# A change to a kernel

A Trainium2 kernel in raw Bass. Each change is traced through the code before it is run; then its result is given, and at the end why.

## The inputs

The reference program's inputs, by name, type and shape:

~~~text
x: float32 [8, 256, 128]
cond_64: float32 [8, 64]
mask_BxS_bf1: bool [8, 256]
L0_cond_g_norm: float32 [128]
L0_cond_Wq: float32 [128, 1024]
L0_cond_Wkv: float32 [128, 128]
L0_cond_q_scale: float32 [64]
L0_cond_k_scale: float32 [64]
L0_cond_null_attn_bias: float32 [16]
L0_cond_w0: float32 [1, 128]
L0_cond_b0: float32 [128]
L0_cond_g0: float32 [128]
L0_cond_w1: float32 [128, 128]
L0_cond_b1: float32 [128]
L0_cond_g1: float32 [128]
L0_cond_w2: float32 [128, 16]
L0_cond_b2: float32 [16]
L0_cond_Wout: float32 [1024, 128]
L0_cond_g_out: float32 [128]
L0_ffn_clip_x: float32 [1]
L0_ffn_clip_down: float32 [1]
L0_ffn_w_gate: float32 [352, 128]
L0_ffn_w_up: float32 [352, 128]
L0_ffn_w_down: float32 [128, 352]
~~~

## The kernel

This version passes the check below. Parts that the changes do not touch are left out, as marked.

~~~python
from contextlib import ExitStack
import concourse.bass as bass
from concourse import mybir
F32 = mybir.dt.float32
F32R = mybir.dt.float32r
BF16 = mybir.dt.bfloat16
I8 = mybir.dt.int8
I32 = mybir.dt.int32
U8 = mybir.dt.uint8
U16 = mybir.dt.uint16
ALU = mybir.AluOpType
ACT = mybir.ActivationFunctionType
AX = mybir.AxisListType
P = 128
B, N, C = 8, 256, 128
H, D = 16, 64
HP = H // 2
I = 352
# ... lines 19 to 24 left out
NEG = -1.0e38
KEYS1 = N + 2
# ... lines 27 to 30 left out
GB = 4
# ... lines 32 to 34 left out
        self.at = at
# ... lines 36 to 42 left out
        self.made = c + 1 if 4 <= c + 1 < GB * B else None
# ... lines 44 to 52 left out
def heads(at):
    b, h = at // GB, at % GB * GH
    return [(b * H + h + i, b % 2, h + i) for i in range(GH)]
# ... lines 56 to 58 left out
LOOP = GB * B - 2
def over_groups(group):
    for at in range(LOOP):
        group(Group(at))
def build(nc, x, cond, mask, g_norm, Wq, Wkv, q_scale, k_scale, null_bias, w0, b0, g0, w1, b1, g1, w2, b2,
          Wout, g_out, clip_x, clip_down, w_gate, w_up, w_down, out):
    table_dram = nc.dram_tensor("relative_table", [H, TABW], F32, kind="Internal")
    with ExitStack() as ctx:
        def sb(name, shape, dt=F32):
            return ctx.enter_context(nc.sbuf_tensor(name, shape, dt))
        def sem(name):
            return ctx.enter_context(nc.semaphore(name))
        prob = sb("prob", [P, 2, H, KEYS])
        early = prob[:, 1, :, :].rearrange("p h k -> p (h k)")
        wq = early[:, 0:H * D]
        xT0 = early[:, H * D + 4 * C:H * D + 4 * C + N]
        hidn = early[:, H * D:H * D + 2 * C].rearrange("p (t c) -> p t c", t=2)
        late = prob[:, 0, :, :].rearrange("p h k -> p (h k)")
        wrow = late[:, 0:3 * IT * P].rearrange("p (k t c) -> p k t c", k=3, t=IT)
        ident = sb("ident", [P, P])
        identb = sb("identb", [P, P], BF16)
        neghalf = sb("neghalf", [P, 16])
        X = sb("X", [P, 2 * B, C])
        gcol = sb("gcol", [P, 1])
        wqh = sb("wqh", [P, H * D], F32R)
        wql = sb("wql", [P, H * D], F32R)
        wkv = sb("wkv", [P, 2 * D])
# ... lines 86 to 103 stand in the diff
        sel = sb("sel", [P, 2])
        mask_u = sb("mask_u", [1, B * N], U8)
        mask_min = sb("mask_min", [1, 1], I32)
        mrow = sb("mrow", [1, B, KEYS1 + KEYS0], BF16)
        ones_row = sb("ones_row", [1, P], BF16)
        bias = sb("bias", [P, H, BW])
        w1s = sb("w1s", [P, C])
        w2s = sb("w2s", [P, H])
        b2c = sb("b2c", [H, 1])
        hidT = sb("hidT", [P, N])
        table = sb("table", [H, TABW])
# ... lines 115 to 143 left out
        qn = sb("qn", [P, 8, D])
        qT = [sb(f"qT{i}", [P, HP, N]) for i in range(2)]
        score = sb("score", [P, 4, KEYS])
        negmax = sb("negmax", [P, 2, H, 2])
        rowsum = sb("rowsum", [P, 2, H, 2])
        rrow = sb("rrow", [P, 2, H, 2])
        pT = sb("pT", [P, 4, 3 * P])
        pTe = sb("pTe", [P, 4, 3 * P])
        oT = sb("oT", [P, 2, HP, N])
        pnT = sb("pnT", [P, P])
        ost = sb("ost", [P, 2, 6])
        omv = sb("omv", [P, 2, 2])
        ors = sb("ors", [P, 2])
# ... lines 157 to 162 stand in the diff
        asc = sb("asc", [P, 2])
        ainv = sb("ainv", [P, 2])
        spare_o = oT[:, :, :, :].rearrange("p a k n -> p (a k n)")
        words = B * N // 4
# ... lines 167 to 172 left out
        table_load = sb("table_load", [P, 3])
# ... lines 174 to 184 left out
        bank = [two[:, i, :] for two in (front, back) for i in range(2)]
        bank += [psum(f"bank{i}", 1)[:, 0, :] for i in range(4, 8)]
        score_ps = bank[0:4]
        val_ps, q_ps, qT_ps, misc = bank[4:8]
        front_tails, back_tails = front[:, :, 3 * P:4 * P], back[:, :, 3 * P:4 * P]
        def halves(ps):
            return ps[:, 0:N].rearrange("p (t c) -> p t c", t=2)
        def y_turned(m):
            return front_tails if m < B - 2 else halves(qT_ps)
        def null_out(m):
            return (bank[3][:, 3 * P:4 * P] if m < B - 1 else qT_ps[:, 0:P])[0:2 * H, :]
        def y_out(t):
            return misc[:, t * P:t * P + P]
        gate_ps, up_ps, down_ps = bank[0:3], bank[3:6], bank[6:8]
# ... lines 199 to 205 stand in the diff
        table_pad, table_out, stored = sem("table_pad"), sem("table_out"), sem("stored")
# ... lines 207 to 213 stand in the diff
        mask_ready = sem("mask_ready")
        mlp_made, mlp_stat, mlp_aggr, mlp_eps, mlp_rstd, mlp_norm, mlp_t, mlp_a = (sem(n) for n in (
            "mlp_made", "mlp_stat", "mlp_aggr", "mlp_eps", "mlp_rstd", "mlp_norm", "mlp_t", "mlp_a"))
        table_ready = sem("table_ready")
        null_v, null_a = sem("null_v"), sem("null_a")
        null_column, null_zero = sem("null_column"), sem("null_zero")
        w_v, w_t, w_a = sem("w_v"), sem("w_t"), sem("w_a")
        ffn_w = sem("ffn_w")
        x_stat, x_aggr, x_eps, x_rstd, x_norm = (sem(n) for n in ("x_stat", "x_aggr", "x_eps", "x_rstd", "x_norm"))
        xT_done, xT_ready, xT_low, kv_done, kv_ready = (sem(n) for n in (
            "xT_done", "xT_ready", "xT_low", "kv_done", "kv_ready"))
        w_pad, unull_done, unull_ready, vnull_ready, sig_exp = (sem(n) for n in (
            "w_pad", "unull_done", "unull_ready", "vnull_ready", "sig_exp"))
        wq_high, wq_low, ld_w1 = sem("wq_high"), sem("wq_low"), sem("ld_w1")
        k_n2, k_clamp, k_rk, kz_ready, kT_done, kT_ready = (sem(n) for n in (
            "k_n2", "k_clamp", "k_rk", "kz_ready", "kT_done", "kT_ready"))
        q_done, q_sq, q_n2, q_clamp, q_rq, q_norm, qT_done, qT_ready = (sem(n) for n in (
            "q_done", "q_sq", "q_n2", "q_clamp", "q_rq", "q_norm", "qT_done", "qT_ready"))
        s_done, scored, exped, inverted, normed = (sem(n) for n in (
            "s_done", "scored", "exped", "inverted", "normed"))
        pT_done, pT_ready, o_done, oT_ready = (sem(n) for n in ("pT_done", "pT_ready", "o_done", "oT_ready"))
        pTe_ready = sem("pTe_ready")
        n_done, n_ready, y_done, y_stat, y_aggr, y_eps, y_rstd, y_norm, yT_done, yT_ready, y_max = (sem(n) for n in (
            "n_done", "n_ready", "y_done", "y_stat", "y_aggr", "y_eps", "y_rstd", "y_norm", "yT_done", "yT_ready",
            "y_max"))
        f_v, spread, xq_ready, gu_done, gate_ready, h_ready, hmax_ready, hq_ready, down_done = (
            sem(n) for n in ("f_v", "spread", "xq_ready", "gu_done", "gate_ready", "h_ready", "hmax_ready",
                             "hq_ready", "down_done"))
# ... lines 242 to 248 stand in the diff
        x_dram = x.rearrange("b (t p) c -> p (b t) c", p=P)
        out_dram = out.rearrange("b (t p) c -> p (b t) c", p=P)
        def row(v):
# ... lines 252 to 254 left out
        def line(v):
            return v.rearrange("(a c) -> a c", a=1)
        block = ctx.enter_context(nc.Block())
        @block.sync
        def _(sp):
            sp.dma_start(X[:, 0:2, :], x_dram[:, 0:2, :]).then_inc(ld_x0, 16)
            for dst, src in ((gcol[:, :], col(g_norm)), (wkv[:, :], Wkv)):
                sp.dma_start(dst, src).then_inc(ld_kv, 16)
            sp.dma_start(mask_u[:, :], mask.rearrange("(a b) n -> a (b n)", a=1)).then_inc(ld_mask, 16)
            sp.dma_start(wq[:, :], Wq).then_inc(ld_wq, 16)
            for dst, src in ((qs_row, line(q_scale)), (ks_row, line(k_scale)), (cond_row, line(cond[0])),
                             (null_row, line(null_bias))):
                sp.dma_start(dst, src).then_inc(ld_keys, 16)
            for dst, src in ((w2s[:, :], w2), (b2c[:, :], col(b2))):
                sp.dma_start(dst, src).then_inc(ld_w2, 16)
# ... lines 270 to 282 left out
            for dst, src in ((gout[:, :], col(g_out)),
                             (clips[:, 0:1], row(clip_x)), (clips[:, 1:2], row(clip_down))):
                sp.dma_start(dst, src).then_inc(ld_misc, 16)
            sp.wait_ge(w_pad, 2)
            for dst, src in ((wrow[:, 0, 0:IT - 1, :], w_gate[0:(IT - 1) * P, :].rearrange("(t p) c -> p t c", p=P)),
# ... lines 288 to 291 left out
                sp.dma_start(dst, src).then_inc(ld_ffn, 16)
# ... lines 293 to 300 left out
        def _(pool):
            pool.memset(ident[:, :], 0.0).then_inc(consts, 1)
            pool.memset(neghalf[:, :], -0.5).then_inc(consts, 1)
            pool.iota(pos_i[:, :], pattern=[[1, N]], base=0, channel_multiplier=0).then_inc(iota_done, 1)
# ... lines 305 to 312 stand in the diff
            pool.memset(vnull[:, :, :], 0.0).then_inc(consts, 1)
            pool.memset(unull[:, :, :], 0.0).then_inc(null_zero, 1)
            pool.memset(pnT[:, :], 0.0).then_inc(null_zero, 1)
            def power(src, dst, n, width, before, clamped, done, eps):
                before()
                if eps:
                    pool.tensor_scalar(src, src, EPS, 1.0, ALU.add, ALU.mult).then_inc(clamped, 1)
                else:
                    pool.tensor_scalar(src, src, 1e-24, None, ALU.max).then_inc(clamped, 1)
                pool.wait_ge(clamped, n + 1)
                pool.tensor_tensor(dst, src, neghalf[:, 0:width], ALU.pow).then_inc(done, 1)
            def x_power(n):
                power(mv[:, :, 1], rstd[:, :], n, 2, lambda: held(pool, x_aggr, 2 * (n + 1), pool_passed),
                      x_eps, x_rstd, True)
# ... lines 327 to 332 left out
            def y_power(m):
                power(omv[:, :, 1], ors[:, :], m, 2, lambda: held(pool, y_aggr, 2 * (m + 1), pool_passed),
                      y_eps, y_rstd, True)
# ... lines 336 to 343 stand in the diff
            power(kn2[:, :], rk[:, :], 0, 3, lambda: held(pool, k_n2, 2, pool_passed), k_clamp, k_rk, False)
            q_power(1, 1)
            pool.wait_ge(keys_ready, 1)
            pool.tensor_copy(bias[:, :, 0:1], nb.unsqueeze(2)).then_inc(null_column, 1)
            q_power(2, 2)
            x_power(1)
            q_power(3, 3)
            def normalise(pair):
                held(pool, inverted, pair[0][0] // 2 + 1, pool_passed)
                for _, par, h in pair:
                    for t, cols in ((1, slice(0, KEYS1)), (0, slice(KEYS1, KEYS1 + KEYS0))):
                        pool.tensor_scalar(prob[:, par, h, cols], prob[:, par, h, cols], rrow[:, par, h, t:t + 1],
                                           1.0, ALU.mult, ALU.mult).then_inc(normed, 1)
            def group(s):
                if s.turned is not None:
                    normalise(heads(s.turned)[2:4])
                if s.at == 2:
                    x_power(2)
                if s.g == 1 and s.prev is not None:
                    y_power(s.prev)
                if s.made is not None:
                    q_power(s.made, s.made % 4)
                if s.g == 3 and s.b + 3 < B:
# ... lines 367 to 377 stand in the diff
                    normalise(heads(at)[0:2])
                    normalise(heads(at)[2:4] if at == LOOP else heads(at)[2:3])
                y_power(B - 1)
            over_groups(group)
            ending()
            pool.wait_ge(f_v, 2)
            pool.tensor_scalar(sgu[:, :, :], wsc[:, 0:2, :], asc[:, 0:1], 1.0, ALU.mult, ALU.mult).then_inc(sgu_ready, 1)
            for k in range(4):
                pool.wait_ge(last_ready, 2 * (k + 1))
                pool.tensor_tensor(hT[:, IT - 1, 512 * k:512 * k + 512], last_gate[:, k % 2, :], last_up[:, k % 2, :],
                                   ALU.mult).then_inc(last_done, 1)
            pool.wait_ge(scaled, 2)
# ... lines 390 to 401 stand in the diff
                    act.wait_ge(xT_low, n - 1)
                act.copy(halves(xTh[n % 2]), ps).then_inc(xT_ready, 1)
                act.copy(halves(xTr), ps[:, ::-1, ::-1]).then_inc(xT_ready, 1)
            def kv_evac(n, ps):
                act.wait_ge(kv_done, n + 1)
                act.copy(kv[:, :, :], ps).then_inc(kv_ready, 1)
            def v_copy(n):
                if n > 1:
                    act.wait_ge(o_done, GB * (n - 1))
                act.wait_ge(kv_ready, n + 1)
                act.copy(val[n % 2][:, :, :], kv[:, :, D:2 * D]).then_inc(v_ready, 1)
            def kT_evac(n, ps):
                act.wait_ge(kT_done, n + 1)
                act.copy(kT[n % 2][:, :].rearrange("p (b k) -> p b k", b=2)[:, :, 1:P + 1], ps).then_inc(kT_ready, 1)
            def yT_evac(m):
                act.wait_ge(yT_done, m + 1)
                if m == B - 1:
                    act.wait_ge(raw_max, 1)
                act.activation(halves(yT[:, m * N:m * N + N]), y_turned(m), ACT.Copy,
                               scale=gout[:, 0:1]).then_inc(yT_ready, 1)
            def q_square(c, ps):
                act.wait_ge(q_done, c + 1)
                act.wait_ge(q_n2, c) if c > 0 else None
# ... lines 425 to 457 stand in the diff
            mask_v = mask_u[:, :].rearrange("p (b n) -> p b n", b=B)[:, :, ::-1].rearrange("p b (t k) -> p b t k", t=2)
            act.activation(keys1, mask_v, ACT.Copy, scale=-NEG, bias=NEG).then_inc(mask_ready, 1)
            act.wait_ge(ld_v, 16 * 2)
            act.wait_ge(consts, 6)
            for a in range(2):
                for t in range(2):
                    dst = vnull[a * D:a * D + D, :, :].rearrange("p k h -> p (k h)")[:, 2 * a + t::2 * H + 4]
                    act.copy(dst, vcol[a * D:a * D + D, 0:1].broadcast_to([D, HP])).then_inc(vnull_ready, 1)
            def exponent(head):
                g, par, h = head
                for t, cols in ((1, slice(0, KEYS1)), (0, slice(KEYS1, KEYS1 + KEYS0))):
# ... lines 469 to 472 left out
            def pT_evac(at, i):
# ... lines 474 to 477 left out
                act.copy(pT[:, h % 4, :], bank[i][:, 0:3 * P]).then_inc(pT_ready, 1)
# ... lines 479 to 485 left out
            def group(s):
# ... lines 487 to 513 left out
                if s.first and s.g == 1:
# ... lines 515 to 517 left out
                    for t in range(2):
                        act.activation(unull[0:2 * H, t, :], misc[0:2 * H, 0:C], ACT.Copy,
                                       scale=sel[0:2 * H, t:t + 1]).then_inc(unull_ready, 1)
# ... lines 521 to 548 left out
            for k in range(4):
                for f in range(IT):
# ... lines 551 to 554 left out
                    if f < IT - 1:
                        if n > 1:
                            act.wait_ge(h_ready, n - 1)
                        act.activation(gate[:, n % 2, :], gate_ps[f][:, :], ACT.Silu,
                                       scale=sgu[:, 0, f:f + 1]).then_inc(gate_ready, 1)
                    else:
                        if k > 1:
                            act.wait_ge(last_done, k - 1)
                        if k < 2:
                            cols = slice(512 * (k + 2), 512 * (k + 2) + 512)
                            act.wait_ge(x8, k + 3)
                            act.copy(xqb[:, cols], xq[:, cols]).then_inc(xq_ready, 1)
                        act.activation(last_gate[:, k % 2, :], gate_ps[f][:, :], ACT.Silu,
                                       scale=sgu[:, 0, f:f + 1]).then_inc(last_ready, 1)
                        act.activation(last_up[:, k % 2, :], up_ps[f][:, :], ACT.Copy,
                                       scale=sgu[:, 1, f:f + 1]).then_inc(last_ready, 1)
# ... lines 571 to 575 left out
        def _(pe):
            def xT_make(n, t, ps):
                if t == 0:
                    pe.wait_ge(x_norm, 2 * (n + 1))
                product = pe.transpose(ps[:, t, :], xn[:, t, :], ident[:, :])
                if t == 1:
                    product.then_inc(xT_done, 1)
# ... lines 583 to 602 left out
            def q_make(c, q, par, ps):
                pe.wait_ge(q_norm, c)
                for xx, ww in ((xTh, wqh), (xTh, wql), (xTl, wqh)):
                    last = pe.matmul(ps[:, :], xx[par][:, P * (q % 2):P * (q % 2) + P],
                                     ww[:, 512 * (q // 2):512 * (q // 2) + 512], start=xx is xTh and ww is wqh,
                                     stop=xx is xTl)
                last.then_inc(q_done, 1)
            def q_make_first(q):
                if q == 3:
                    pe.wait_ge(q_norm, 1)
                pe.matmul(q_ps0[q][:, :], xT0[:, P * (q % 2):P * (q % 2) + P],
                          wq[:, 512 * (q // 2):512 * (q // 2) + 512], start=True, stop=True).then_inc(q_done, 1)
            def qT_make(c):
# ... lines 616 to 618 left out
                for k in range(4):
                    head_pair = qn[:, 2 * k:2 * k + 2, :].rearrange("p a d -> p (a d)")
                    last = pe.transpose(qT_ps[:, k * P:k * P + P], head_pair, ident[:, :])
                last.then_inc(qT_done, 1)
            def keep_busy(count, ps):
                for _ in range(count):
                    pe.transpose(ps[:, 0:P], ident[:, :], ident[:, :])
            def mlp_turn(layer):
                pe.wait_ge(mlp_norm, 2 * (layer + 1))
                for t in range(2):
                    last = pe.transpose(bank[0][:, t * P:t * P + P], hidn[:, t, :], ident[:, :])
# ... lines 630 to 659 stand in the diff
            q_make_first(0)
            pe.wait_ge(wkv_ready, 1)
            for t in range(2):
                kv_make(0, t, halves(misc))
# ... lines 664 to 669 stand in the diff
            pe.wait_ge(ld_w2, 16 * 2)
            pe.wait_ge(mlp_a, 2)
            pe.matmul(bank[1][0:H, 0:N], w2s[:, :], hidT[:, :], start=True, stop=True).then_inc(mlp_made, 1)
# ... lines 673 to 675 left out
            keep_busy(4, idle)
            pe.wait_ge(kv_ready, 1)
            pe.wait_ge(kz_ready, 1)
            pe.transpose(misc[:, 2 * P:3 * P], kz[:, 2, :], ident[:, :])
            for t in range(2):
                kT_make(0, t, halves(misc))
# ... lines 682 to 688 left out
            def w_turn(k):
# ... lines 690 to 695 left out
                for t in range(IT):
                    last = pe.matmul(score_ps[k % 2][:, t * P:t * P + P], wintb[:, k, t, :], identb[:, :],
# ... lines 698 to 703 left out
            def null_output():
# ... lines 705 to 707 left out
                for k in range(HP):
                    last = pe.matmul(misc[0:2 * H, 0:C], vnull[:, k, :], wout[:, k, :], start=k == 0,
# ... lines 710 to 727 left out
            def y_null(m):
                pe.wait_ge(n_ready, m + 1)
                for t in range(2):
                    pe.matmul(y_out(t), pnT[:, :], unull[:, t, :], start=False, stop=True,
                              skip_group_check=True).then_inc(y_done, 1)
            def scores(s, pair, masked):
# ... lines 734 to 743 left out
                for t, at, c0 in ((1, 0, 0), (0, KEYS1, P + 1)):
                    for a in range(2):
                        rows = slice(a * D, a * D + D)
# ... lines 747 to 751 left out
            def values(at):
                m, g = at // GB, at % GB
                if g == 0:
                    pe.wait_ge(v_ready, m + 1)
                last_group = at == GB * B - 1
                turned = pTe if at == LOOP else pT
                ps = q_ps if last_group else val_ps
                if at > 0 and not last_group:
                    pe.wait_ge(oT_ready, at)
                for pair in range(2):
                    if at == LOOP:
                        pe.wait_ge(pTe_ready, 2 * pair + 2)
                    else:
                        pe.wait_ge(pT_ready, GH * (at - 1 if at > LOOP else at) + 2 * pair + 2)
                    for blk, c0, c1, i0 in ((1, 0, N, 0), (0, N, N + P, P)):
                        for a in range(2):
                            last = pe.matmul(ps[a * D:a * D + D, pair * N + i0:pair * N + N], val[m % 2][:, blk, :],
                                             turned[:, 2 * pair + a, c0:c1], start=blk == 1, stop=blk == 0,
                                             skip_group_check=True)
                last.then_inc(o_done, 1)
# ... lines 772 to 789 left out
            def turn(s, i):
                g, par, h = heads(s.turned)[i]
                if s.live:
                    pe.wait_ge(scored, 2 * (heads(s.at)[i][0] + 1))
                else:
                    pe.wait_ge(pTe_ready, i + 1)
                if g == H * B - 1:
                    pe.wait_ge(last_normed, 2)
                else:
                    pe.wait_ge(normed, 2 * g + 2)
                if i < 2:
                    low_make(s, i)
                if i == 3 and s.null is not None and s.live:
                    null_weights(s.null)
                for k, c0 in enumerate((KEYS1 + 1, P + 2, 1)):
                    product = pe.transpose(bank[i][:, k * P:k * P + P], prob[:, par, h, c0:c0 + P], ident[:, :])
                product.then_inc(pT_done, 1)
# ... lines 807 to 820 left out
            def ending(masked):
# ... lines 822 to 830 left out
                turn(s, 2)
                turn(s, 3)
# ... lines 833 to 836 left out
                turn(s, 0)
                turn(s, 1)
                values(LOOP - 1)
                turn(s, 2)
                turn(s, 3)
# ... lines 842 to 852 stand in the diff
                        y_products(at, pair)
                y_null(s.null)
                for k in range(3):
                    w_turn(k)
                down_scale_turn()
                keep_busy(8, q_ps)
            def group(s, masked):
                if s.at == 2:
                    first_scores(s, masked)
                    values(s.summed)
# ... lines 863 to 870 left out
                if s.at == 0:
                    for t in range(2):
                        xT_make(1, t, halves(misc))
# ... lines 874 to 879 left out
                    y_null(s.prev)
                if s.made is not None:
                    if s.made % 4 == 0:
# ... lines 883 to 888 stand in the diff
                    turn(s, 1)
                if s.quarter is not None:
                    qT_make(s.quarter)
                if s.turned is not None:
                    turn(s, 2)
                    turn(s, 3)
            def over_partitions(k):
                pe.wait_ge(f_v, 1 + 3 * k)
                pe.transpose(misc[:, 0:P], amax[:, k:k + 1].broadcast_to([P, P]), ident[:, :]).then_inc(spread, 1)
            def ffn():
# ... lines 899 to 916 left out
                for k in range(3):
# ... lines 918 to 920 left out
                    for j in range(4):
                        i0 = (4 * k + j) * P
                        for f in range(IT):
                            last = pe.matmul(down_ps[k % 2][:, j * P:j * P + P], hqb[:, f, i0:i0 + P], wT[:, 2, f, :],
# ... lines 925 to 944 left out
        def _(dve):
            def x_stats(n):
                for t in range(2):
                    dve.bn_stats(stat[:, t, :], X[:, 2 * n + t, :]).then_inc(x_stat, 1)
                held(dve, x_stat, 2 * (n + 1), dve_passed)
                for t in range(2):
                    dve.bn_aggr(mv[:, t, :], stat[:, t, :]).then_inc(x_aggr, 1)
            def x_normalise(n):
                dve.wait_ge(x_rstd, n + 1)
                dve.wait_ge(x_aggr, 2 * (n + 1))
                for t in range(2):
                    dve.tensor_scalar(xn[:, t, :], X[:, 2 * n + t, :], mv[:, t, 0:1], rstd[:, t:t + 1],
                                      ALU.subtract, ALU.mult).then_inc(x_norm, 1)
# ... lines 958 to 966 left out
            def k_scale_out(src, t):
                dst = kz[:, t, :].rearrange("p (a r) -> p a r", r=D)
                return dve.scalar_tensor_tensor(dst, src.unsqueeze(1).broadcast_to([P, 2, D]), rk[:, t:t + 1],
                                                qks.unsqueeze(1).broadcast_to([P, 2, D]), ALU.mult, ALU.mult)
            def k_normalise(n):
                dve.wait_ge(k_rk, n + 1)
                for t in range(2):
                    last = k_scale_out(kv[:, t, 0:D], t)
                last.then_inc(kz_ready, 1)
            def q_norm2(c, q):
                dve.wait_ge(q_sq, c + 1)
                dve.tensor_reduce(qn2[:, q, :], sq[:, :, :], AX.X, ALU.add).then_inc(q_n2, 1)
            def q_normalise(c, q, ps):
# ... lines 980 to 982 left out
                dve.tensor_tensor(qn[:, :, :], ps[:, :].rearrange("p (h d) -> p h d", d=D),
                                  rq[:, q, :].unsqueeze(2).broadcast_to([P, 8, D]), ALU.mult).then_inc(q_norm, 1)
            def qT_evac(c, q, par):
                dve.wait_ge(qT_done, c + 1)
                dve.tensor_copy(qT[par][:, 4 * (q // 2):4 * (q // 2) + 4, P * (q % 2):P * (q % 2) + P],
                                qT_ps[:, :].rearrange("p (k i) -> p k i", k=4)).then_inc(qT_ready, 1)
            def mlp_stats(layer):
                dve.wait_ge(mlp_made, layer + 1)
                for t in range(2):
                    dve.bn_stats(mst[:, t, :], hid_ps[:, t, :]).then_inc(mlp_stat, 1)
                held(dve, mlp_stat, 2 * (layer + 1), dve_passed)
                for t in range(2):
                    dve.bn_aggr(mmv[:, t, :], mst[:, t, :]).then_inc(mlp_aggr, 1)
            def mlp_normalise(layer):
                dve.wait_ge(mlp_rstd, layer + 1)
                dve.wait_ge(mlp_aggr, 2 * (layer + 1))
# ... lines 999 to 1022 stand in the diff
            dve.wait_ge(keys_ready, 1)
            dve.tensor_tensor_reduce(ksq[:, 2, :], condk, condk, 1.0, 0.0, ALU.mult, ALU.add,
                                     kn2[:, 2:3]).then_inc(null_v, 1)
            q_norm2(1, 1)
            dve.wait_ge(mlp_made, 3)
            dve.wait_ge(ld_w2, 16 * 2)
            dve.tensor_scalar(table[:, P - 1:TABW], bank[1][0:H, 0:N], b2c[:, 0:1], None,
                              ALU.add).then_inc(table_ready, 1)
            q_normalise(0, 0, q_ps0[0])
# ... lines 1032 to 1037 stand in the diff
            dve.wait_ge(ld_x, 16)
            x_stats(1)
# ... lines 1040 to 1052 stand in the diff
                    dve.wait_ge(ld_ffn, 16 * 5)
                    dve.tensor_reduce(wmax[:, 0:2, :], wrow[:, 0:2, :, :], AX.X, ALU.max,
                                      apply_absolute_value=True).then_inc(w_v, 1)
                if h == 1:
                    dve.tensor_reduce(wmax[:, 2, 0:1], wrow[:, 2, :, :].rearrange("p t c -> p (t c)"), AX.X, ALU.max,
                                      apply_absolute_value=True).then_inc(w_v, 1)
                    dve.wait_ge(w_v, 2)
                    dve.tensor_copy(wmax[:, 2, 1:IT], wmax[:, 2, 0:1].broadcast_to([P, IT - 1])).then_inc(ffn_w, 1)
                    dve.wait_ge(ffn_w, 1)
                    dve.tensor_scalar(wsc[:, :, :], wmax[:, :, :], 1.0 / QMAX, 1e-30, ALU.mult,
# ... lines 1063 to 1065 left out
                if h in (2, 3, 4):
                    k = h - 2
                    dve.wait_ge(ffn_w, 3)
                    dve.tensor_tensor(wint[:, k, :, :], wrow[:, k, :, :],
                                      winv[:, k, :].unsqueeze(2).broadcast_to([P, IT, P]), ALU.mult).then_inc(ffn_w, 1)
# ... lines 1071 to 1100 left out
            def y_normalise(m):
                dve.wait_ge(y_rstd, m + 1)
                for t in range(2):
                    dve.tensor_scalar(yn[:, t, :], y_out(t), omv[:, t, 0:1], ors[:, t:t + 1],
                                      ALU.subtract, ALU.mult).then_inc(y_norm, 1)
            def yT_absmax(m):
                dve.wait_ge(yT_ready, m + 1)
                dve.tensor_reduce(ymax[:, m:m + 1], yT[:, m * N:m * N + N], AX.X, ALU.max,
                                  apply_absolute_value=True).then_inc(y_max, 1)
# ... lines 1110 to 1114 left out
            def last_normalise():
                _, par, h = heads(GB * B - 1)[3]
                dve.wait_ge(inverted, 2 * GB * B)
                for t, cols in ((1, slice(0, KEYS1)), (0, slice(KEYS1, KEYS1 + KEYS0))):
                    dve.tensor_scalar(prob[:, par, h, cols], prob[:, par, h, cols], rrow[:, par, h, t:t + 1],
                                      None, ALU.mult).then_inc(last_normed, 1)
            def group(s):
                if s.g == 2 and s.prev is not None:
                    y_normalise(s.prev)
# ... lines 1124 to 1130 left out
                if s.first:
                    dve.wait_ge(ld_bias[s.g], 16 * 2)
                score_pair(heads(s.at)[0:2])
                if s.turned is not None:
# ... lines 1135 to 1145 stand in the diff
                    q_norm2(s.made, s.made % 4)
                if s.quarter > 2:
                    qT_evac(s.quarter, s.quarter % 4, s.quarter // 4 % 2)
                if s.at == 1:
                    x_stats(2)
                if s.at == 2:
                    x_normalise(2)
                if s.at == GB:
# ... lines 1154 to 1158 left out
                if s.g == 0 and s.prev is not None and s.b + 2 < B:
                    x_normalise(s.b + 2)
# ... lines 1161 to 1163 left out
                    xT_split_low(s.b + 2, s.b % 2)
                if s.g == 2 and s.b + 3 < B:
                    x_stats(s.b + 3)
            def pTe_copy(i):
# ... lines 1168 to 1177 stand in the diff
                score_pair(heads(LOOP + 1)[0:2])
                invert(heads(LOOP)[2:4])
                score_pair(heads(LOOP + 1)[2:4])
                pTe_copy(0)
                pTe_copy(1)
                invert(heads(LOOP + 1)[0:2])
                oT_copy(LOOP - 1)
                pTe_copy(2)
                pTe_copy(3)
                invert(heads(LOOP + 1)[2:4])
                last_normalise()
# ... lines 1189 to 1194 stand in the diff
                ffn_weights(3)
# ... lines 1196 to 1209 stand in the diff
                dve.tensor_reduce(gmax[:, k:k + 1], misc[:, 0:P], AX.X, ALU.max).then_inc(g_max, 1)
                dve.wait_ge(g_max, k + 1)
                dve.scalar_tensor_tensor(asc[:, k:k + 1], sig[:, k:k + 1], 1.0 / QMAX, gmax[:, k:k + 1], ALU.mult,
                                         ALU.mult).then_inc(f_v, 1)
                dve.wait_ge(f_v, 2 + 3 * k)
                dve.reciprocal(ainv[:, k:k + 1], asc[:, k:k + 1]).then_inc(f_v, 1)
                dve.wait_ge(f_v, 3 + 3 * k)
            def h_absmax(k, f):
                if f == IT - 1:
                    dve.wait_ge(last_done, k + 1)
                else:
                    dve.wait_ge(h_ready, k * (IT - 1) + f + 1)
# ... lines 1222 to 1228 stand in the diff
                if k == 3:
                    dve.wait_ge(yT_ready, B)
                dve.tensor_scalar(xq[:, cols], yT[:, cols], ainv[:, 0:1], None, ALU.mult).then_inc(x8, 1)
                if k < 2:
                    dve.wait_ge(x8, k + 1)
                    dve.tensor_copy(xqb[:, cols], xq[:, cols]).then_inc(xq_ready, 1)
            dve.wait_ge(sgu_ready, 1)
            for k in range(4):
                for f in range(IT - 1):
                    n = k * (IT - 1) + f
                    dve.wait_ge(gate_ready, n + 1)
                    dve.scalar_tensor_tensor(hT[:, f, 512 * k:512 * k + 512], up_ps[f][:, :], sgu[:, 1, f:f + 1],
                                             gate[:, n % 2, :], ALU.mult, ALU.mult).then_inc(h_ready, 1)
# ... lines 1242 to 1248 left out
            dve.tensor_reduce(amax[:, 1:2], hmax[:, :], AX.X, ALU.max).then_inc(f_v, 1)
            scales(1)
            def h_quantise(k):
                for f in range(IT):
                    cols = slice(512 * k, 512 * k + 512)
# ... lines 1254 to 1299 left out
~~~

## The check

Each version is built for the chip and then run in the instruction-level simulator with its race detector on. The run must end, and the outputs must be finite and agree with the reference within bounds. A version can fail by a data race, a semaphore race, a deadlock, NaN or inf, wrong values, a read of memory that it has not written, or a refusal by the build. The simulator fills memory that was never written with NaN and refuses most reads of bytes that still belong to an earlier tile. The race detector takes semaphore waits and drains, with what follows from them, as order. Queue order serves between TensorE's matmuls and transposes, except in the row-tile case below; on another engine it does not order a compute instruction's write after an earlier compute instruction's read, whatever the distance. It also counts as data races, when nothing orders them, two engines on one PSUM bank and 32-partition quadrant, reads included; two matmuls from different row tiles of one tiling mode into one bank and quadrant; and two Pool instructions in which different Q7 cores both read or both write the same 16 partitions, the cores being counted from each operand's start partition. A wait on an engine's compute instruction covers its earlier compute instructions. Most reads of SBUF or PSUM bytes last written under another tensor's name are refused, padding included.

## Change 1, to the kernel above

~~~diff
--- before.py
+++ after.py
@@ -86,18 +86,16 @@
         wout = sb("wout", [P, HP, C])
         gout = sb("gout", [P, 1])
         at = H * D + 4 * C + N
-        rows, at = early[0:1, at:at + 3 * C + 4 * D + H], at + 3 * C + 4 * D + H
+        rows, at = early[:, at:at + C], at + C
+        pos, at = early[:, at:at + N], at + N
+        pos_i, at = early[0:1, at:at + N].bitcast(I32), at + N
         ones, at = early[0:1, at:at + P], at + P
-        wb0, at = early[0:2, at:at + C], at + C
-        pos, at = early[0:2, at:at + N], at + N
-        pos_i = early[0:1, at:at + N].bitcast(I32)
-        g0_row, g1_row, b1_row = (rows[0:1, C * i:C * i + C] for i in range(3))
-        qs_row, ks_row, qks_row, cond_row = (rows[0:1, 3 * C + D * i:3 * C + D * i + D] for i in range(4))
-        null_row = rows[0:1, 3 * C + 4 * D:3 * C + 4 * D + H]
-        key_rows = rows[0:1, 3 * C + 2 * D:3 * C + 4 * D + H]
+        scales_row = early[0:1, at:at + 4 * D + H]
+        qs_row, ks_row, qks_row, cond_row = (scales_row[:, D * i:D * i + D] for i in range(4))
+        null_row, key_rows = scales_row[:, 4 * D:4 * D + H], scales_row[:, 2 * D:4 * D + H]
         spread_keys = sb("spread_keys", [P, 2 * D + H])
         qks, condk, nb = spread_keys[:, 0:D], spread_keys[:, D:2 * D], spread_keys[:, 2 * D:2 * D + H]
-        gcols = sb("gcols", [P, 2])
+        gcols = sb("gcols", [P, 5])
         vcol = sb("vcol", [P, 1])
         vnull = sb("vnull", [P, HP, 2 * H])
         unull = sb("unull", [P, 2, C])
@@ -157,6 +155,7 @@
         yn = sb("yn", [P, 2, C])
         yT = sb("yT", [P, B * N])
         ymax = sb("ymax", [P, B])
+        gabs = sb("gabs", [P, 1])
         yraw = sb("yraw", [P, 1])
         amax = sb("amax", [P, 2])
         gmax = sb("gmax", [P, 2])
@@ -199,7 +198,7 @@
         last_down_ps = bank[2:6]
         q_ps0 = [bank[i] for i in (5, 2, 4, 5)]
         hid_ps = bank[1][:, 0:N].rearrange("p (t c) -> p t c", t=2)
-        gcols_ps, keys_ps = qT_ps[:, 0:2], qT_ps[:, P:P + 2 * D + H]
+        gcols_ps, keys_ps = qT_ps[:, 0:P], qT_ps[:, P:P + 2 * D + H]
         ld_x0, ld_x, ld_kv, ld_wq, ld_keys, ld_mlp0, ld_g, ld_b1, ld_w2, ld_mask, ld_misc, ld_wout, ld_ffn = (
             sem(n) for n in ("ld_x0", "ld_x", "ld_kv", "ld_wq", "ld_keys", "ld_mlp0", "ld_g", "ld_b1", "ld_w2",
                              "ld_mask", "ld_misc", "ld_wout", "ld_ffn"))
@@ -207,7 +206,8 @@
         ld_v, sel_ready, min_ready = sem("ld_v"), sem("sel_ready"), sem("min_ready")
         ld_bias = [sem(f"ld_bias{k}") for k in range(4)]
         consts = sem("consts")
-        iota_done, pos_ready = sem("iota_done"), sem("pos_ready")
+        iota_done, pos_ready, rows_zero, ones_done = (sem(n) for n in (
+            "iota_done", "pos_ready", "rows_zero", "ones_done"))
         wkv_ready, qks_ready = sem("wkv_ready"), sem("qks_ready")
         gcols_done, gcols_ready, keys_done, keys_ready = (sem(n) for n in (
             "gcols_done", "gcols_ready", "keys_done", "keys_ready"))
@@ -242,7 +242,7 @@
         res_ready = [sem(f"res_ready{k}") for k in range(3)]
         res_last, sig_ready, last_normed = sem("res_last"), sem("sig_ready"), sem("last_normed")
         g_max, sgu_ready, raw_max = sem("g_max"), sem("sgu_ready"), sem("raw_max")
-        ident_b = sem("ident_b")
+        ident_b, gabs_ready = sem("ident_b"), sem("gabs_ready")
         dve_passed, pool_passed = sem("dve_passed"), sem("pool_passed")
         x8, h8, last_ready, last_done, scaled, v_ready = (sem(n) for n in (
             "x8", "h8", "last_ready", "last_done", "scaled", "v_ready"))
@@ -305,8 +305,7 @@
             pool.wait_ge(consts, 2)
             pool.affine_select(out=ident[:, :], in_=ident[:, :], compare_op=ALU.not_equal, fill=1.0, base=0,
                                pattern=[[-1, P]], channel_multiplier=1).then_inc(consts, 1)
-            pool.memset(pos[:, :], 1.0).then_inc(iota_done, 1)
-            pool.memset(ones[:, :], 1.0).then_inc(iota_done, 1)
+            pool.memset(ones[:, :], 1.0).then_inc(ones_done, 1)
             pool.memset(bias[:, :, P + 1:P + 2], NEG).then_inc(consts, 1)
             pool.memset(table[:, 0:P - 1], NEG).then_inc(table_pad, 1)
             pool.memset(mrow[:, :, 0:KEYS1 + 1:P + 1], 0.0).then_inc(consts, 1)
@@ -336,8 +335,8 @@
             def mlp_power(layer):
                 power(mmv[:, :, 1], mrs[:, :], layer, 2, lambda: held(pool, mlp_aggr, 2 * (layer + 1), pool_passed),
                       mlp_eps, mlp_rstd, True)
+            x_power(0)
             mlp_power(0)
-            x_power(0)
             mlp_power(1)
             q_power(0, 0)
             pool.wait_ge(null_v, 1)
@@ -367,11 +366,11 @@
                     x_power(s.b + 3)
                 if s.kv is not None:
                     k_power(s.kv)
-                normalise(heads(s.at)[0:2])
-                if s.b == B - 1 and s.g == 1:
+                if s.b == B - 1 and s.g == 0:
                     pool.wait_ge(n_done, s.b)
                     pool.memset(wrow[:, 0:2, IT - 1, :], 0.0).then_inc(w_pad, 1)
                     pool.memset(wrow[:, 2, IT - 1, IL:P], 0.0).then_inc(w_pad, 1)
+                normalise(heads(s.at)[0:2])
             def ending():
                 normalise(heads(LOOP - 1)[2:4])
                 for at in (LOOP, LOOP + 1):
@@ -390,12 +389,13 @@
             pool.tensor_tensor(res[:, 4:8, :], res[:, 4:8, :], X[:, 4:8, :], ALU.add).then_inc(res_ready[1], 1)
         @block.scalar
         def _(act):
-            for dst, src in ((wb0[0:1, :], line(w0[0])), (wb0[1:2, :], line(b0))):
-                act.dma_start(dst, src).then_inc(ld_mlp0, 16)
-            for dst, src in ((g0_row, line(g0)), (g1_row, line(g1))):
-                act.dma_start(dst, src).then_inc(ld_g, 16)
+            act.wait_ge(rows_zero, 1)
+            for i, src in enumerate((w0[0], b0)):
+                act.dma_start(rows[i:i + 1, :], line(src)).then_inc(ld_mlp0, 16)
+            for i, src in enumerate((g0, g1)):
+                act.dma_start(rows[2 + i:3 + i, :], line(src)).then_inc(ld_g, 16)
+            act.dma_start(rows[4:5, :], line(b1)).then_inc(ld_b1, 16)
             act.dma_start(w1s[:, :], w1).then_inc(ld_w1, 16)
-            act.dma_start(b1_row, line(b1)).then_inc(ld_b1, 16)
             def xT_evac(n, ps):
                 act.wait_ge(xT_done, n + 1)
                 if n > 1:
@@ -425,33 +425,35 @@
                 act.activation(sq[:, :, :], ps[:, :].rearrange("p (h d) -> p h d", d=D), ACT.Square).then_inc(q_sq, 1)
             def mlp_silu(layer):
                 act.wait_ge(mlp_t, layer + 1)
-                act.activation(hidT[:, :], bank[0][:, 0:N], ACT.Silu, scale=gcols[:, layer:layer + 1]).then_inc(mlp_a, 1)
+                act.activation(hidT[:, :], bank[0][:, 0:N], ACT.Silu,
+                               scale=gcols[:, 2 + layer:3 + layer]).then_inc(mlp_a, 1)
             act.wait_ge(consts, 2)
             act.activation(table_load[:, 0:1], neghalf[:, 0:1], ACT.Silu)
             act.wait_ge(gcols_done, 1)
-            act.copy(gcols[:, :], gcols_ps).then_inc(gcols_ready, 1)
+            act.copy(gcols[:, :], gcols_ps[:, 0:5]).then_inc(gcols_ready, 1)
             act.wait_ge(gcols_ready, 1)
-            mlp_silu(0)
             act.wait_ge(xT_done, 1)
             act.wait_ge(ld_kv, 16 * 2)
             act.activation(xT0[:, :], misc[:, 0:N], ACT.Copy, scale=gcol[:, 0:1]).then_inc(xT_ready, 1)
             act.copy(xTr[:, :], misc[:, 0:N][:, ::-1]).then_inc(xT_ready, 1)
+            mlp_silu(0)
+            act.wait_ge(ld_wq, 16)
+            act.activation(wqh[:, 0:512], wq[:, 0:512], ACT.Copy, scale=gcol[:, 0:1]).then_inc(wq_high, 1)
             q_square(0, q_ps0[0])
             kv_evac(0, halves(misc))
             act.wait_ge(keys_done, 1)
             act.copy(spread_keys[:, :], keys_ps).then_inc(keys_ready, 1)
             q_square(1, q_ps0[1])
             mlp_silu(1)
+            act.activation(table_load[:, 1:2], neghalf[:, 0:1], ACT.Exp)
             q_square(2, q_ps0[2])
-            act.activation(table_load[:, 1:2], neghalf[:, 0:1], ACT.Exp)
+            act.activation(wqh[:, 512:1024], wq[:, 512:1024], ACT.Copy, scale=gcol[:, 0:1]).then_inc(wq_high, 1)
             act.wait_ge(kT_done, 1)
             for par in range(2):
                 act.copy(kT[par][:, 0:KEYS1:P + 1], misc[:, 2 * P:2 * P + 2]).then_inc(null_a, 1)
             kT_evac(0, halves(misc))
             v_copy(0)
             q_square(3, q_ps0[3])
-            act.wait_ge(ld_wq, 16)
-            act.activation(wqh[:, :], wq[:, :], ACT.Copy, scale=gcol[:, 0:1]).then_inc(wq_high, 1)
             act.wait_ge(ld_mask, 16)
             act.wait_ge(consts, 5)
             keys1 = mrow[0:1, :, 0:KEYS1].rearrange("p b (t k) -> p b t k", t=2)[:, :, :, 1:P + 1]
@@ -630,30 +632,28 @@
                 last.then_inc(mlp_t, 1)
             idle = bank[3]
             pe.wait_ge(consts, 3)
-            keep_busy(8, idle)
+            keep_busy(6, idle)
             pe.wait_ge(pos_ready, 1)
-            pe.wait_ge(iota_done, 3)
             pe.wait_ge(ld_mlp0, 16 * 2)
             for t in range(2):
-                last = pe.matmul(hid_ps[:, t, :], pos[:, t * P:t * P + P], wb0[:, :], start=True, stop=True)
+                last = pe.matmul(hid_ps[:, t, :], pos[:, t * P:t * P + P], rows[:, :], start=True, stop=True)
             last.then_inc(mlp_made, 1)
-            keep_busy(4, idle)
             pe.wait_ge(ld_g, 16 * 2)
-            for layer, g_row in enumerate((g0_row, g1_row)):
-                last = pe.matmul(gcols_ps[:, layer:layer + 1], g_row, ones[0:1, 0:1], start=True, stop=True)
-            last.then_inc(gcols_done, 1)
-            keep_busy(8, idle)
+            pe.wait_ge(ld_b1, 16)
+            pe.transpose(gcols_ps, rows[:, :], ident[:, :]).then_inc(gcols_done, 1)
+            keep_busy(6, idle)
+            for t in range(2):
+                xT_make(0, t, halves(misc))
+            keep_busy(3, idle)
             mlp_turn(0)
             keep_busy(3, idle)
-            for t in range(2):
-                xT_make(0, t, halves(misc))
             pe.wait_ge(ld_w1, 16)
-            pe.wait_ge(ld_b1, 16)
             pe.wait_ge(mlp_a, 1)
             for t in range(2):
-                pe.matmul(hid_ps[:, t, :], hidT[:, t * P:t * P + P], w1s[:, :], start=True, stop=False,
+                pe.matmul(hid_ps[:, t, :], ident[:, 4:5].broadcast_to([P, P]), rows[:, :], start=True, stop=False,
                           skip_group_check=True)
-                last = pe.matmul(hid_ps[:, t, :], ones[:, :], b1_row, start=False, stop=True, skip_group_check=True)
+                last = pe.matmul(hid_ps[:, t, :], hidT[:, t * P:t * P + P], w1s[:, :], start=False, stop=True,
+                                 skip_group_check=True)
             last.then_inc(mlp_made, 1)
             pe.wait_ge(xT_ready, 1)
             pe.wait_ge(ld_wq, 16)
@@ -664,6 +664,7 @@
             q_make_first(1)
             pe.wait_ge(ld_keys, 16 * 4)
             pe.wait_ge(qks_ready, 1)
+            pe.wait_ge(ones_done, 1)
             pe.matmul(keys_ps, ones[:, :], key_rows, start=True, stop=True).then_inc(keys_done, 1)
             mlp_turn(1)
             keep_busy(3, idle)
@@ -842,11 +843,13 @@
                 for pair in range(2):
                     y_products(LOOP - 1, pair)
                 s = Group(GB * B)
-                for i in range(4):
-                    turn(s, i)
+                turn(s, 0)
+                turn(s, 1)
+                values(LOOP)
+                turn(s, 2)
+                turn(s, 3)
                 pe.wait_ge(yT_ready, B - 1)
                 null_weights(s.null)
-                values(LOOP)
                 values(LOOP + 1)
                 for at in (LOOP, LOOP + 1):
                     for pair in range(2):
@@ -883,6 +886,8 @@
                         if s.first:
                             pe.wait_ge(wq_low, 1)
                         pe.wait_ge(xT_low, s.next)
+                    if s.made == GB + 2:
+                        pe.wait_ge(wq_low, 2)
                     q_make(s.made, s.made % 4, s.made // 4 % 2, q_ps)
                 if s.turned is not None:
                     turn(s, 0)
@@ -999,24 +1004,38 @@
                 for t in range(2):
                     dve.tensor_scalar(hidn[:, t, :], hid_ps[:, t, :], mmv[:, t, 0:1], mrs[:, t:t + 1],
                                       ALU.subtract, ALU.mult).then_inc(mlp_norm, 1)
-            dve.wait_ge(iota_done, 2)
-            dve.tensor_copy(pos[0:1, :], pos_i[:, :]).then_inc(pos_ready, 1)
+            def split_low(half):
+                cols = slice(512 * half, 512 * half + 512)
+                dve.wait_ge(wq_high, half + 1)
+                dve.scalar_tensor_tensor(wql[:, cols], wq[:, cols], gcol[:, 0:1], wqh[:, cols].bitcast(F32), ALU.mult,
+                                         ALU.subtract).then_inc(wq_low, 1)
+            def mask_tail():
+                mask_v = mask_u[:, :].rearrange("p (b n) -> p b n", b=B)
+                dve.tensor_scalar(mrow[0:1, :, KEYS1 + 1:KEYS1 + P + 1], mask_v[:, :, ::-1][:, :, P:N], 1.0, -NEG,
+                                  ALU.subtract, ALU.mult).then_inc(mask_ready, 1)
+            dve.memset(rows[:, :], 0.0).then_inc(rows_zero, 1)
+            dve.memset(pos[:, :], 0.0).then_inc(rows_zero, 1)
+            dve.wait_ge(rows_zero, 2)
+            dve.memset(pos[0:2, :], 1.0).then_inc(rows_zero, 1)
+            dve.wait_ge(rows_zero, 3)
+            dve.wait_ge(iota_done, 1)
+            dve.tensor_copy(pos[0:1, :], pos_i).then_inc(pos_ready, 1)
+            dve.wait_ge(ld_x0, 16)
+            x_stats(0)
+            mlp_stats(0)
+            x_normalise(0)
+            dve.wait_ge(ld_kv, 16 * 2)
+            dve.tensor_scalar(wkv[:, :], wkv[:, :], gcol[:, 0:1], None, ALU.mult).then_inc(wkv_ready, 1)
+            mlp_normalise(0)
             dve.memset(ones_row[0:1, :], 1.0).then_inc(mask_ready, 1)
             dve.wait_ge(consts, 3)
             dve.tensor_reduce(sel[:, ::-1], ident[:, 0:2 * H].rearrange("p (h t) -> p t h", t=2), AX.X,
                               ALU.add).then_inc(sel_ready, 1)
-            mlp_stats(0)
-            dve.wait_ge(ld_x0, 16)
-            x_stats(0)
-            mlp_normalise(0)
-            dve.wait_ge(ld_kv, 16 * 2)
-            dve.tensor_scalar(wkv[:, :], wkv[:, :], gcol[:, 0:1], None, ALU.mult).then_inc(wkv_ready, 1)
-            x_normalise(0)
             dve.wait_ge(ld_mask, 16)
             dve.tensor_reduce(mask_min[:, :], mask_u[:, :].bitcast(U16), AX.X, ALU.min).then_inc(min_ready, 1)
-            mlp_stats(1)
             dve.wait_ge(ld_keys, 16 * 4)
             dve.scalar_tensor_tensor(qks_row, qs_row, SCALE, ks_row, ALU.mult, ALU.mult).then_inc(qks_ready, 1)
+            mlp_stats(1)
             q_norm2(0, 0)
             mlp_normalise(1)
             k_norm2(0)
@@ -1032,6 +1051,7 @@
             dve.wait_ge(k_rk, 1)
             k_scale_out(condk, 2)
             k_normalise(0)
+            mask_tail()
             q_norm2(2, 2)
             qT_evac(0, 0, 0)
             q_normalise(1, 1, q_ps0[1])
@@ -1040,13 +1060,6 @@
             qT_evac(1, 1, 0)
             q_norm2(3, 3)
             q_normalise(2, 2, q_ps0[2])
-            x_normalise(1)
-            dve.wait_ge(wq_high, 1)
-            dve.scalar_tensor_tensor(wql[:, :], wq[:, :], gcol[:, 0:1], wqh[:, :].bitcast(F32), ALU.mult,
-                                     ALU.subtract).then_inc(wq_low, 1)
-            mask_v = mask_u[:, :].rearrange("p (b n) -> p b n", b=B)
-            dve.tensor_scalar(mrow[0:1, :, KEYS1 + 1:KEYS1 + P + 1], mask_v[:, :, ::-1][:, :, P:N], 1.0, -NEG,
-                              ALU.subtract, ALU.mult).then_inc(mask_ready, 1)
             def ffn_weights(h):
                 if h == 0:
                     dve.tensor_copy(identb[:, :], ident[:, :]).then_inc(ident_b, 1)
@@ -1135,11 +1148,15 @@
                     invert(heads(s.turned)[2:4])
                 if s.kz is not None and s.first:
                     k_normalise(s.kz)
+                if s.at == 0:
+                    x_normalise(1)
                 score_pair(heads(s.at)[2:4])
                 if s.at == 0:
                     qT_evac(2, 2, 0)
                     q_normalise(3, 3, q_ps0[3])
                 invert(heads(s.at)[0:2])
+                if s.at < 2:
+                    split_low(s.at)
                 if s.g == 1 and s.prev is not None:
                     y_stats(s.prev)
                 if s.made is not None:
@@ -1168,10 +1185,10 @@
                 dve.wait_ge(pT_done, heads(LOOP)[i][0] + 1)
                 dve.tensor_copy(pTe[:, i, :], bank[i][:, 0:3 * P]).then_inc(pTe_ready, 1)
             def ending():
+                y_normalise(B - 2)
                 score_pair(heads(LOOP)[0:2])
                 invert(heads(LOOP - 1)[2:4])
                 score_pair(heads(LOOP)[2:4])
-                y_normalise(B - 2)
                 oT_copy(LOOP - 2)
                 invert(heads(LOOP)[0:2])
                 ffn_weights(0)
@@ -1189,6 +1206,8 @@
                 yT_absmax(B - 3)
                 ffn_weights(1)
                 clip_scales()
+                dve.wait_ge(ld_misc, 16 * 3)
+                dve.scalar_tensor_tensor(gabs[:, :], gout[:, :], -1.0, gout[:, :], ALU.mult, ALU.max).then_inc(gabs_ready, 1)
                 oT_copy(LOOP)
                 ffn_weights(2)
                 oT_copy(LOOP + 1)
@@ -1196,14 +1215,13 @@
                 ffn_weights(4)
                 y_stats(B - 1)
                 yT_absmax(B - 2)
+                dve.wait_ge(y_max, B - 1)
+                dve.tensor_reduce(ymax[:, B - 1:B], ymax[:, 0:B - 1], AX.X, ALU.max).then_inc(y_max, 1)
                 y_normalise(B - 1)
             over_groups(group)
             ending()
             dve.wait_ge(yT_done, B)
             dve.tensor_reduce(yraw[:, :], qT_ps[:, 0:N], AX.X, ALU.max, apply_absolute_value=True).then_inc(raw_max, 1)
-            dve.wait_ge(raw_max, 1)
-            dve.wait_ge(ld_misc, 16 * 3)
-            dve.tensor_scalar(ymax[:, B - 1:B], yraw[:, :], gout[:, 0:1], None, ALU.mult).then_inc(y_max, 1)
             def scales(k):
                 dve.wait_ge(sig_ready, 2)
                 dve.wait_ge(spread, k + 1)
@@ -1222,7 +1240,10 @@
                 dve.tensor_reduce(hmax[:, k * IT + f:k * IT + f + 1], hT[:, f, 512 * k:512 * k + 512], AX.X, ALU.max,
                                   apply_absolute_value=True).then_inc(hmax_ready, 1)
             dve.wait_ge(y_max, B)
-            dve.tensor_reduce(amax[:, 0:1], ymax[:, :], AX.X, ALU.max, apply_absolute_value=True).then_inc(f_v, 1)
+            dve.wait_ge(raw_max, 1)
+            dve.wait_ge(gabs_ready, 1)
+            dve.scalar_tensor_tensor(amax[:, 0:1], yraw[:, :], gabs[:, 0:1], ymax[:, B - 1:B], ALU.mult,
+                                     ALU.max).then_inc(f_v, 1)
             scales(0)
             for k in range(4):
                 cols = slice(512 * k, 512 * k + 512)
~~~

### Trace

1. Hunks in order, without judgement.
 - SBUF: `rows` becomes `early[:, at:at + C]` on 128 partitions. `pos` also becomes 128 partitions. `pos_i`, `ones` and `scales_row` shift. `gcols` grows to 5 columns and `gabs` is new.
 - PSUM and semaphores: `gcols_ps` becomes `qT_ps[:, 0:P]`. `rows_zero`, `ones_done` and `gabs_ready` are new.
 - Pool: the `pos` memset is removed, `x_power(0)` moves ahead of `mlp_power(0)`, and the `w_pad` memsets move from g 1 to g 0 of the last batch.
 - ACT: loads wait `rows_zero`, five row DMAs go into `rows`, `wqh` is made in two halves, and the silu and table loads are reordered.
 - PE: the first MLP matmul uses all of `pos` and `rows`. Gains come from one transpose, and b1 from `ident[:, 4:5]` broadcast. `values(LOOP)` moves up, and `wq_low` 2 is awaited at `made == GB + 2`.
 - DVE: memsets of `rows` and `pos`, `split_low`, `mask_tail`, `x_normalise(1)` moved into group 0, the `gabs` product, and a new path to `amax[:, 0:1]`.

2. Addresses. `at` starts at 1024 + 512 + 256 = 1792. So `rows` is columns 1792:1920, `pos` 1920:2176, `pos_i` 2176:2432, `ones` 2432:2560, and `scales_row` 2560:2832 (4·64 + 16 = 272). `wq` is 0:1024, `hidn` 1024:1280 and `xT0` 1536:1792. These printed ranges are disjoint.

3. Is `rows` defined before each use? `dve.memset(rows[:, :], 0.0).then_inc(rows_zero, 1)` is the first DVE instruction. `act.wait_ge(rows_zero, 1)` precedes the row DMAs, so DMA writes follow the memset. `pos` is zeroed (rows_zero 2), set to 1 on partitions 0:2 (rows_zero 3), and its row 0 is overwritten after waits on 3 and on `iota_done` 1. `pos_ready` covers all of it. There is no unwritten read.

4. Which DMAs write `rows`, and what does the first reader wait for? ACT issues, in order: `rows[0:1]` and `rows[1:2]` with `ld_mlp0`, `rows[2:3]` and `rows[3:4]` with `ld_g`, then `rows[4:5]` with `ld_b1`. PE runs `pe.wait_ge(pos_ready, 1)`, `pe.wait_ge(ld_mlp0, 16 * 2)` and then `pe.matmul(hid_ps[:, t, :], pos[:, t * P:t * P + P], rows[:, :], start=True, stop=True)`. `rows[:, :]` is the moving operand over all 128 partitions, partitions 2, 3 and 4 included. The wait on `ld_g` comes after `mlp_made`, and `ld_b1` after that.

5. Does something else order that matmul against the DMAs into partitions 2 to 4?
 - DMA before matmul: `ld_mlp0` reaching 32 means only that the two `ld_mlp0` DMAs landed. The Trainium skill's DMA page says completion is not FIFO per issuing engine, and the three other DMAs are issued later anyway. `pos_ready` comes from DVE and `consts` from Pool; neither waits on `ld_g` or `ld_b1`.
 - Matmul before DMA: ACT's only wait before issuing is `rows_zero` 1, which PE does not feed.
 
 So the DMA writes of `rows[2:3]`, `rows[3:4]` and `rows[4:5]` are concurrent with the matmul's read, for t = 0 and t = 1. `pos` is zero on partitions 2 and up, so finite bytes give the same product. The values are safe, but the accesses remain unordered on the same bytes.

6. Later readers of `rows`: the transpose `pe.transpose(gcols_ps, rows[:, :], ident[:, :])` follows `ld_g` 32 and `ld_b1` 16. Its columns 2 and 3 are g0 and g1, matching `gcols[:, 2 + layer:3 + layer]`. The b1 matmul selects partition 4 through `ident[:, 4:5]`, giving b1 in each output row, and the next matmul accumulates onto it. Values agree.

7. Bank sharing in `qT_ps`: ACT copies `gcols_ps[:, 0:5]` while PE could next write `keys_ps`. PE waits `mlp_a` 1 first, and ACT's silu comes after its own wait on `gcols_ready`. That orders the copy ahead.

8. `split_low`: half 0 waits `wq_high` 1 and half 1 waits 2; ACT posts them in that order after `ld_wq` and `ld_kv`. PE's `wq_low` 2 wait stands before `q_make(6)`, the first user of columns 512:1024. DVE posts the halves in groups 0 and 1. The full `Group` arithmetic is left out; `qT_evac(2, ...)` in group 0 suggests that `made` 4 falls at group 1 and 6 at group 3, so no cycle appears.

9. `x_normalise(1)` in group 0: it sits before `score_pair(heads(s.at)[2:4])`, and PE's `xT_make(1, ...)` waits for `x_norm` 4. Before it, DVE needs only the first score pair of group 0. Some PE lines between are left out, so this closes only as far as printed. Overwriting `xn` is safe because DVE has already waited on `mlp_made` 3, which is later on PE than `xT_make(0)`.

10. `w_pad` at g 0: Pool waits `n_done` 7. `turn(s, 3)` issues head transposes after `null_weights`, so those reads might seem to meet the memset. With I = 352 and IT taken as 3, `wrow` spans 9·128 = 1152 columns of `late`, the first heads, while the turned heads are 12 to 15. There is no overlap.

11. Ending: `values(LOOP)` waits `pTe_ready` 4 and `oT_ready` 30. DVE does `oT_copy(LOOP - 1)`, `pTe_copy(2)` and `pTe_copy(3)` without needing `turn(s, 2)` of group 32. No cycle shows. `y_max` counts 7 absmaxes plus the new reduce, 8 in all, and `gabs` is awaited through `gabs_ready`. These close.

12. Weighing: the certain fault is step 5. The first MLP matmuls read partitions 2 to 4 of `rows` while the `ld_g` and `ld_b1` DMAs may write them, with no order in either direction on any schedule. It comes very early in the run. No operand looks illegal enough to stop the build first, and no deadlock precedes it. The forecast is a data race on `rows`.

Verdict before the run: it fails with a data race (chance of passing: 6 in 100).

### Result

The version failed with a data race.

~~~text
RaceCondition: Single-core race (core 0)
READ(prob) without proper synchronization with prior op WRITE(prob) that updates ld_g to 16, but this READ only waited on ld_g >= 0. The prior op is SDMA packets on HWDGE queue of Activation (qActDynamicHW) engines 0 (#2 on engine 0).
Prior Instruction I-808 : ACT DMACopy out=[dt.float32@prob_set+43072:[[16512, 1], [1, 128]]] in=[dt.float32@in_L0_cond_g0_dram_set:[[128, 1], [1, 128]]] queue=qActDynamicHW mode=Copy oob_is_err=True cce_op=AluOpType.bypass single_packet=False ant_dge_precooked=True  update:S[ld_g]+=16
Current Instruction I-2024 :  PE Matmult wait:S[ld_mlp0]>=32 out=[dt.float32@front_set+512:[[1024, 128], [1, 128]]] in=[dt.float32@prob_set+10048:[[16512, 128], [1, 128]], dt.float32@prob_set+10176:[[16512, 128], [1, 128]]] start_tensor_calc=True stop_tensor_calc=True tile_size=(128, 128) tile_position=(0, 0) 
~~~

## Trying a fix

Steps 4 and 5 found this. I-808 is the g0 load into `rows[2:3]`, updating `ld_g` to 16; I-2024 is the first `hid_ps` matmul, with only `ld_mlp0` at 32. A repair can put `ld_g` 32 and `ld_b1` 16 ahead of that full-partition read.

~~~diff
--- before.py
+++ after.py
@@ -636,9 +636,9 @@
             pe.wait_ge(pos_ready, 1)
             pe.wait_ge(ld_mlp0, 16 * 2)
+            pe.wait_ge(ld_g, 16 * 2)
+            pe.wait_ge(ld_b1, 16)
             for t in range(2):
                 last = pe.matmul(hid_ps[:, t, :], pos[:, t * P:t * P + P], rows[:, :], start=True, stop=True)
             last.then_inc(mlp_made, 1)
-            pe.wait_ge(ld_g, 16 * 2)
-            pe.wait_ge(ld_b1, 16)
             pe.transpose(gcols_ps, rows[:, :], ident[:, :]).then_inc(gcols_done, 1)
             keep_busy(6, idle)
~~~

All five row DMAs then precede both first matmuls, and the transpose and b1 matmuls follow on the same queue. ACT issues those DMAs after `rows_zero` 1 alone, so the earlier waits form no cycle. Semaphore counts and space stay as they are. The remaining risk is a second fault behind this early one, in the moved `w_pad`, `x_normalise(1)` or the ending, where some lines are left out; the printed orders there appear to hold. Chance of passing: 77 in 100.

The patched version passed the check.

The run confirms that waiting for `ld_g` 32 and `ld_b1` 16 first cures the race, and that the hunks the forecast doubted pass together; none was run alone, and the patched version was not run on a chip. It keeps the shared `rows` and adds no order beyond what a full-partition read needs. It gives up the overlap of the first matmuls with the g0, g1 and b1 loads. No other printed place needs mending. The forecast said only that the printed orders appeared to hold; that the left-out lines hold too rests on the run alone.

## Why change 1 failed

The rule that decides is the check's: a DMA's write and an engine's read of the same bytes need an order from semaphore waits or drains between them, whatever the other operand holds. Before the change the matmul read `wb0`, two partitions that only the two `ld_mlp0` loads wrote, while g0, g1 and b1 lay in other columns.

On a chip the product likely stays right: `pos` is zero from partition 2 up, so the zeroed word and the finite loaded word both contribute 0. By the code only the checker objects; not run.

The trace in hindsight. The forecast of the trace was right, and steps 4 and 5 decided it. The message names one DMA and one matmul; by the code, the g1 and b1 loads and the matmul of the other t stood in the same way.

Step 9 says "DVE needs only the first score pair of group 0". The printed code also has `dve.wait_ge(ld_bias[s.g], 16 * 2)` under `s.first`, and further DVE lines of that group are left out.

Step 8 guessed the `Group` arithmetic, and step 10 guessed IT = 3 and the turned heads. The patched version leaves all of that as change 1 has it, and it passed, so the check finds no fault there; the guessed values themselves are not shown by it.

To carry over. When separately loaded rows are merged into one zero-padded matmul operand, check that every DMA into bytes the matmul reads, in any partition, is ordered against it: awaited before it, or issued only after a wait on the matmul. This holds even where the other operand is zero.
